# A change to a kernel

A Trainium2 kernel in raw Bass. Each change is traced through the code before it is run; then its result is given, and at the end why.

## The inputs

From the reference program:

~~~python
kernel_name = 'mk_decoder_preln_d1_seqx_r4_195fe3'
~~~

The reference program's inputs, by name, type and shape:

~~~text
x: float32 [16, 128, 1024]
ctx_4096: float32 [16, 128, 1024]
L0_attn_Wq: float32 [1024, 1024]
L0_attn_Wk: float32 [1024, 256]
L0_attn_Wv: float32 [1024, 256]
L0_attn_Wo: float32 [1024, 1024]
L0_ffn_W_res: float32 [16, 1024]
L0_ffn_W_pre: float32 [4, 1024]
L0_ffn_W_post: float32 [4, 1024]
L0_ffn_H_res_base: float32 [4, 4]
L0_ffn_H_pre_base: float32 [4]
L0_ffn_H_post_base: float32 [4]
L0_ffn_gate: float32 [1]
L0_ffn_W_branch: float32 [256, 256]
~~~

## The kernel

This version passes the check below. Parts that the changes do not touch are left out, as marked.

~~~python
from contextlib import ExitStack
import numpy as np
import concourse.bass as bass
from concourse import mybir
P = 128
B = 16
T = 128
D = 1024
KD = D // P
HALF = 512
NH, NKV, HD = 32, 8, 32
GROUP = NH // NKV
# ... lines 13 to 15 left out
LN_EPS = 1e-5
NS = 4
# ... lines 18 to 23 stand in the diff
AT_POST = NS * NS
AT_MEAN = AT_POST + NS
AT_SD = AT_MEAN + 1
FACTS = AT_SD + 1
# ... lines 28 to 34 left out
AX = mybir.AxisListType
def attention_phase(nc, x, wq, wk, wv, wo, ident, causal, rope, x1):
    wo_v = wo.rearrange("(G s j d) n -> G j s d n", G=2, s=STRIPS, j=GROUP)
    with ExitStack() as ctx:
        def sb(name, shape, dt, stack=ctx):
            return stack.enter_context(nc.sbuf_tensor(name, shape, dt))
        def sem(name):
            return ctx.enter_context(nc.semaphore(name))
# ... lines 43 to 79 left out
        ps_qkv = ctx.enter_context(nc.psum_tensor("ps_qkv", [P, 3, HALF], F32))
# ... lines 81 to 119 left out
        block = ctx.enter_context(nc.Block())
# ... lines 121 to 129 left out
        def _(sp):
# ... lines 131 to 134 left out
            def body(b, attend, project, norm, first=False):
                if not attend and project:
                    for k in range(KD):
                        if k >= 2:
                            sp.wait_ge(w_hi_done, k - 1)
                            sp.wait_ge(w_lo_done, k - 1)
                        rows = slice(k * P, (k + 1) * P)
                        st = w_stage[:, k % 2, :]
                        sp.dma_start(st[:, 0:D], wq[rows, :]).then_inc(w_in[k % 2], 16)
                        sp.dma_start(st[:, D:D + KVW], wk[rows, :]).then_inc(w_in[k % 2], 16)
                        sp.dma_start(st[:, D + KVW:QKVW], wv[rows, :]).then_inc(w_in[k % 2], 16)
                if norm and (not isinstance(b, int) or b > -2):
                    sp.wait_ge(xT_ps, 2 * (b + 2))
                    sp.wait_ge(const_in, 48)
                    sp.dma_start(xin[:], x[b + 2]).then_inc(x_in, 16)
                if attend:
                    if first:
                        sp.wait_ge(w_hi_done, KD)
                        sp.wait_ge(w_lo_done, KD)
                        for n in range(2 * KD):
                            if n >= 2:
                                sp.wait_ge(wo_hi_done, n - 1)
                                sp.wait_ge(wo_lo_done, n - 1)
                            c, half = n // 2, n % 2
                            for s in range(STRIPS):
                                sp.dma_start(wo_stage[s * HD:(s + 1) * HD, n % 2, :],
                                             wo_v[c // GROUP, c % GROUP, s, :, half * HALF:(half + 1) * HALF]
                                             ).then_inc(wo_in[n % 2], 16)
                        sp.wait_ge(wo_hi_done, 2 * KD)
                        sp.wait_ge(wo_lo_done, 2 * KD)
                    else:
                        sp.wait_ge(x1_out, 16 * b)
                    sp.wait_ge(const_in, 48)
                    sp.dma_start(xres[:], x[b]).then_inc(xres_in, 16)
                    sp.wait_ge(x1_done, 2 * b + 2)
                    sp.wait_ge(const_in, 48)
                    sp.dma_start(x1[b], xres[:]).then_inc(x1_out, 16)
# ... lines 172 to 174 left out
        def _(pe):
# ... lines 176 to 307 left out
        def _(act):
# ... lines 309 to 362 left out
        def _(dve):
# ... lines 364 to 368 left out
            def body(b, attend, project, norm, first=False):
                c = b + 2
                def norm_stats():
# ... lines 372 to 378 left out
                    nc.vector.tensor_scalar(veps[:], mv[:, 1:2], LN_EPS, None, ALU.add).then_inc(stat_step, 1)
                def norm_apply():
                    dve.wait_ge(rstd_done, c + 1)
                    nc.vector.tensor_scalar(xin[:], xin[:], mv[:, 0:1], rstd[:], ALU.subtract, ALU.mult).then_inc(xn_done, 1)
                def attend_out(G):
                    dve.wait_ge(ah_done, 2 * b + G + 1)
                    nc.vector.tensor_tensor(aT_lo[:, G, :, :], ps_a[:, G, :].rearrange("p (j t) -> p j t", j=GROUP),
                                            aT_hi[:, G, :, :].bitcast(F32), ALU.subtract).then_inc(al_done, 1)
                def x_lo(half):
                    dve.wait_ge(xh_done, 2 * c + half + 1)
                    nc.vector.tensor_tensor(xT_lo[:, 4 * half:4 * half + 4, :], ps_t[:].rearrange("p (k t) -> p k t", k=4),
                                            xT_hi[:, 4 * half:4 * half + 4, :].bitcast(F32),
                                            ALU.subtract).then_inc(xl_done, 1)
                def rope_bank(n):
# ... lines 393 to 396 left out
                    src = ps_qkv[:, n, 0:w].rearrange("p (a c i) -> p a c i", a=a, c=c)
# ... lines 398 to 402 left out
                    for lo, hi in ((0, HD // 2), (HD // 2, 0)):
                        to, of = slice(lo, lo + HD // 2), slice(hi, hi + HD // 2)
# ... lines 405 to 407 left out
                if project and not attend:
                    for k in range(KD):
                        dve.wait_ge(w_hi_done, k + 1)
                        nc.vector.tensor_tensor(w_lo[:, k, :], w_stage[:, k % 2, :], w_hi[:, k, :].bitcast(F32),
                                                ALU.subtract).then_inc(w_lo_done, 1)
                if attend:
                    row_negm(b, 0)
                    row_negm(b, 1)
                    for g in range(NKV):
                        dve.wait_ge(e_done, 8 * b + g + 1)
                        hs = slice(g * GROUP, (g + 1) * GROUP)
                        nc.vector.reciprocal(rl[:, hs], lsum[:, hs]).then_inc(rl_done, 1)
                        if first:
                            for half in range(2):
# ... lines 422 to 424 left out
                                nc.vector.tensor_tensor(wo_lo[:, g, cols], wo_stage[:, half, :],
                                                        wo_hi[:, g, cols].bitcast(F32), ALU.subtract).then_inc(wo_lo_done, 1)
# ... lines 427 to 453 left out
                if attend:
                    dve.wait_ge(xres_in, 16 * (b + 1))
                    for n in range(2):
                        cols = slice(n * HALF, (n + 1) * HALF)
                        dve.wait_ge(o_ps, 2 * b + n + 1)
                        nc.vector.tensor_tensor(xres[:, cols], ps_s[:, n, :], xres[:, cols], ALU.add).then_inc(x1_done, 1)
# ... lines 460 to 462 left out
        def _(pool):
            nc.gpsimd.memset(mhalf[:], -0.5).then_inc(mhalf_set, 1)
            pool.wait_ge(mhalf_set, 1)
            def body(b, attend, project, norm, first=False):
                def norm_rstd():
                    pool.wait_ge(stat_step, 4 * (b + 2) + 4)
                    nc.gpsimd.tensor_tensor(rstd[:], veps[:], mhalf[:], ALU.pow).then_inc(rstd_done, 1)
                if attend:
                    for g in range(NKV):
                        pool.wait_ge(rl_done, 8 * b + g + 1)
                        nc.gpsimd.tensor_tensor(prob[:, g % 3, :, :], prob[:, g % 3, :, :],
                                                rl[:, g * GROUP:(g + 1) * GROUP].rearrange("p (j o) -> p j o", o=1).to_broadcast([P, GROUP, T]),
                                                ALU.mult).then_inc(p_done, 1)
                        if norm and g == 2:
                            norm_rstd()
                elif norm:
                    norm_rstd()
                if project:
                    for n in range(3):
                        at = slice(n * HALF, min((n + 1) * HALF, D + KVW))
# ... lines 483 to 489 stand in the diff
        def sem(name):
            return ctx.enter_context(nc.semaphore("c_" + name))
# ... lines 492 to 564 left out
        x3_done = sem("x3_done"); x3T_ps = sem("x3T_ps"); x3T_done = sem("x3T_done"); lg_ps = sem("lg_ps")
        pool_step = sem("pool_step"); rs_done = sem("rs_done"); h_step = sem("h_step"); he_done = sem("he_done")
# ... lines 567 to 582 stand in the diff
            body(B + 1, 1, near=False, far=False, last=False, tail=True, ahead=False)
        def later(b, first):
            return not isinstance(b, int) or b > first
        def turns(n, par):
            return n // 2 if isinstance(n, int) else (n - par) // 2
        facts_v = facts[:, :, :].rearrange("p (u s) n -> p u s n", s=2)
# ... lines 589 to 591 left out
        def _(sp):
            sp.dma_start(cin[:], ctx_in[0]).then_inc(cin_in, 16)
            sp.dma_start(mats[:], dft).then_inc(const_in, 16)
            sp.dma_start(xin[:], x1[0]).then_inc(x_in, 16)
            sp.dma_start(idf[:], ident).then_inc(const_in, 16)
            sp.dma_start(w24_sb[:], w24).then_inc(const_in, 16)
            sp.dma_start(base_sb[:], base).then_inc(const_in, 16)
            sp.dma_start(wb_sb[:], wb.rearrange("(k p) n -> p k n", k=2)).then_inc(const_in, 16)
            def body(b, par, near, far, last, tail, ahead):
                if tail:
                    sp.wait_ge(y_done, b - 1)
                    sp.dma_start(rows[b - 2], row[par][:]).then_inc(row_out[par], 16)
                if ahead:
                    sp.wait_ge(chi_done, b + 2)
                    sp.wait_ge(clo_done, b + 2)
                    sp.dma_start(cin[:], ctx_in[b + 2]).then_inc(cin_in, 16)
                    sp.wait_ge(xn_done, b + 2)
                    sp.dma_start(xin[:], x1[b + 2]).then_inc(x_in, 16)
                if far:
                    if near or last:
                        if later(b, 0):
                            sp.wait_ge(x2_done, 2 * b)
                    sp.dma_start(xres[:], x1[b]).then_inc(xres_in, 16)
            iterations(sp, body)
            for i in range(2):
                sp.wait_ge(row_out[i], 8 * B)
        @block.tensor
        def _(pe):
# ... lines 620 to 713 left out
        def _(act):
# ... lines 715 to 721 left out
            def normalise(n):
                act.wait_ge(nb2_step, 2 * (n + 1))
# ... lines 724 to 729 stand in the diff
                c = b + 1
                def key_spectrum(i, src):
# ... lines 732 to 734 left out
                    nc.scalar.activation(spec[1 - par][i][:], src, ACT.Copy).then_inc(k_done, 1)
# ... lines 736 to 749 left out
                if last:
                    act.wait_ge(pool_step, PS * (b - 1) + 2)
                    if tail and later(b, 2):
                        act.wait_ge(row_out[1 - par], 16 * turns(b - 1, 1 - par))
                    nc.scalar.activation(row[1 - par][:, 0:D], x2[:], ACT.Identity, bias=nb3[:, 1:2],
# ... lines 755 to 760 stand in the diff
                    for n in range(2):
# ... lines 762 to 769 left out
                if near:
                    act.wait_ge(ntop_done, c + 1)
                    for i in range(KD):
                        nc.scalar.activation(ex[:, i, :], corr[:, i, :], ACT.Exp,
                                             bias=ntop[:, i:i + 1]).then_inc(exp_done, 1)
# ... lines 775 to 780 stand in the diff
                        nc.scalar.activation(spec[1 - par][i][:], src, ACT.Copy).then_inc(v_done, 1)
            iterations(act, body)
        @block.vector
        def _(dve):
            dve.wait_ge(fwd_hi_done, 1)
            nc.vector.tensor_tensor(fwd_lo[:, :, :], mats[:, 0:4, :], fwd_hi[:, :, :].bitcast(F32),
                                    ALU.subtract).then_inc(fwd_lo_done, 1)
            def norm2_stats(n):
# ... lines 789 to 793 left out
                nc.vector.bn_aggr(mv2[:], st2[:, :, :]).then_inc(n2_step, 1)
# ... lines 795 to 800 stand in the diff
                def products():
                    for i, src in enumerate((f_b, f_b, f_c, f_c)):
                        if i % 2 == 0:
                            dve.wait_ge(ws_ps, 2 * b + i // 2 + 1)
                            if i == 0:
                                dve.wait_ge(v_done, 2 * b + 2)
# ... lines 807 to 812 stand in the diff
                        if k == 1:
                            dve.wait_ge(lg_ps, b)
                            dve.wait_ge(rs_done, b)
                            ins = nc.vector.scalar_tensor_tensor(lg[:], logits, rs[:], base_sb[:], ALU.mult, ALU.add)
# ... lines 817 to 820 left out
                        if k == 3:
                            ins = nc.vector.tensor_tensor(hd[:, :, :], pp, hx[:].rearrange("p (a o) -> p a o", o=1).to_broadcast([P, 2, NS]), ALU.subtract)
                        if k == 4:
                            ins = nc.vector.tensor_scalar(fact(m, 1 - par, 0, NS * NS), lg[:, 0:NS * NS], 1.0 / TAU, None, ALU.mult)
                        if k == 5:
                            dve.wait_ge(he_done, b)
                            ins = nc.vector.tensor_reduce(hs[:], he[:, :, :], AX.X, ALU.add)
                        if k == 6:
                            ins = nc.vector.reciprocal(hr[:], hs[:])
                        if k == 7:
                            ins = nc.vector.tensor_scalar(fact(m, 1 - par, AT_POST, NS), he[:, 1, :], hr[:, 1:2], None, ALU.mult)
# ... lines 832 to 837 stand in the diff
                        dve.wait_ge(h_step, HS * m + HS)
                        if later(b, 1):
                            dve.wait_ge(xpT_ps, b - 1)
                        ins = nc.vector.tensor_scalar(xp[:], x, hp[:, 0:1], None, ALU.mult)
                    else:
# ... lines 843 to 848 stand in the diff
                        dve.wait_ge(corr_ps, 2 * c)
                    for i in range(2):
                        dve.wait_ge(k_done, 2 * c + i + 1)
                        nc.vector.tensor_tensor(tq[i][:], f_a, spec[1 - par][i][:], ALU.mult).then_inc(tq_done, 1)
                if far:
                    products()
                if ahead:
                    norm2_stats(b + 2)
                if near:
                    for i in range(KD):
                        if i % 4 == 0:
# ... lines 860 to 869 stand in the diff
                    dve.wait_ge(rest_done, 8 * c + 8)
                    nc.vector.tensor_reduce(ninth[:], rest[:, :, :], AX.X, ALU.max).then_inc(ninth_done, 1)
                if last:
                    h_steps(3, 4)
                if near:
                    dve.wait_ge(ninth_done, c + 1)
                    if far:
                        dve.wait_ge(wT_ps, b + 1)
                    for i in range(KD):
# ... lines 879 to 884 stand in the diff
                if last:
                    h_steps(5, 8)
                    branch_in(0)
                if far:
# ... lines 889 to 891 left out
                for n in range(2):
                    if far:
# ... lines 894 to 899 stand in the diff
                    branch_in(3)
                if far:
# ... lines 902 to 907 stand in the diff
                    nc.vector.memset(pause[:, 3:4], 0.0)
# ... lines 909 to 914 stand in the diff
            for at, value in ((mhalf, -0.5), (one, 1.0), (rms_eps, RMS_EPS), (minus, -1.0)):
                nc.gpsimd.memset(at, value).then_inc(consts_set, 1)
            pool.wait_ge(consts_set, 4)
            TT = nc.gpsimd.tensor_tensor
            def split_context(n, par):
# ... lines 920 to 922 left out
                TT(c_lo[par][:], cin[:], c_hi[par][:].bitcast(F32), ALU.subtract).then_inc(clo_done, 1)
            def norm2(n):
                pool.wait_ge(n2_step, 4 * n + 4)
                TT(rstd2[:], ve2[:], mhalf, ALU.pow).then_inc(rstd2_done, 1)
                pool.wait_ge(rstd2_done, n + 1)
                TT(nb2[:, 0:1], mv2[:, 0:1], rstd2[:], ALU.mult).then_inc(nb2_step, 1)
                pool.wait_ge(nb2_step, 2 * n + 1)
                TT(nb2[:, 1:2], nb2[:, 0:1], minus, ALU.mult).then_inc(nb2_step, 1)
            norm2(0)
            split_context(0, 0)
            def body(b, par, near, far, last, tail, ahead):
                c = b + 1
                if ahead:
                    split_context(b + 2, par)
                    norm2(b + 2)
                if near:
                    pool.wait_ge(wrec_done, c + 1)
                    TT(wgt[:, :, :], wgt[:, :, :], wrec[:].rearrange("p (k o) -> p k o", o=1).to_broadcast([P, KD, T]),
                       ALU.mult).then_inc(w_done, 1)
                if far:
                    def step(k, ins):
                        ins.then_inc(pool_step, 1)
                        pool.wait_ge(pool_step, PS * b + k)
                    pool.wait_ge(n3_step, N3 * b + 4)
                    TT(rstd3[:], ve3[:], mhalf, ALU.pow).then_inc(rstd3_done, 1)
                    pool.wait_ge(rstd3_done, b + 1)
                    step(1, TT(nb3[:, 0:1], mv3[:, 0:1], rstd3[:], ALU.mult))
                    step(2, TT(nb3[:, 1:2], nb3[:, 0:1], minus, ALU.mult))
                    step(3, TT(fact(b, par, AT_SD, 1), ve3[:], rstd3[:], ALU.mult))
                    step(4, TT(fact(b, par, AT_MEAN, 1), mv3[:, 0:1], one, ALU.mult))
                    step(5, TT(ms[:, 0:1], mv3[:, 1:2], rstd3[:], ALU.mult))
                    step(6, TT(ms[:, 1:2], ms[:, 0:1], rstd3[:], ALU.mult))
                    step(7, TT(ms[:, 2:3], ms[:, 1:2], rms_eps, ALU.add))
                    if last:
# ... lines 957 to 989 stand in the diff
            def __init__(self, name, first, to, steps):
                self.first, self.count, self.steps = first, to - first, steps
                self.xr = [sb(f"xr_{name}{i}", [P, ROW]) for i in range(2)]
                self.ot = [sb(f"ot_{name}{i}", [P, D]) for i in range(2)]
                self.row_in = [sem(f"row_in_{name}{i}") for i in range(2)]
                self.stored = [sem(f"stored_{name}{i}") for i in range(2)]
                self.mixed = sem(f"mixed_{name}")
        by_pe, by_dve = Mixer("pe", 0, PE_SEQS, 1), Mixer("dve", PE_SEQS, B, PRODUCTS)
        now = [sb(f"now{i}", [P, NC]) for i in range(2)]
        now_done = sem("now_done")
        mean = [sb(f"mean{i}", [P, 1]) for i in range(2)]
# ... lines 1001 to 1022 stand in the diff
            sp.dma_start(ident_sb[:], ident).then_inc(id_in, 16)
            def bring(m, n, i):
                sp.dma_start(m.xr[i][:], rows[m.first + n]).then_inc(m.row_in[i], 16)
            def keep(m, n, i):
                sp.wait_ge(m.mixed, m.steps * (n + 1))
                sp.wait_ge(gate_in, 16)
                sp.dma_start(out[m.first + n], m.ot[i][:]).then_inc(m.stored[i], 16)
            mixers = (by_pe, by_dve)
# ... lines 1031 to 1038 stand in the diff
                            bring(m, n + 2, n % 2)
            for m in mixers:
                for i in range(2):
                    sp.wait_ge(m.stored[i], 16 * ((m.count + 1 - i) // 2))
        @block.tensor
        def _(pe):
            m = by_pe
            def mix(n, i, first):
                pe.wait_ge(m.row_in[i], turn(n, i) + 16)
                pe.wait_ge(diag_done, n + 1)
                if not first:
                    pe.wait_ge(m.mixed, n - 1)
                for to in range(NS):
                    for j in range(NS + 1):
                        at = NS * to + j if j < NS else N2 + to
# ... lines 1054 to 1157 stand in the diff
                dve.wait_ge(m.row_in[i], turn(n, i) + 16)
                if not first:
# ... lines 1160 to 1162 left out
                for j in range(NS + 1):
                    for to in range(NS):
                        dst = o[:, to * C:(to + 1) * C]
                        if j == 0:
                            r = nc.vector.tensor_scalar(dst, x[:, 0:C], w[:, NS * to:NS * to + 1], w[:, NC - 1:NC], ALU.mult, ALU.add)
                        else:
                            at = NS * to + j if j < NS else N2 + to
# ... lines 1170 to 1181 stand in the diff
                    pool.wait_ge(by_pe.mixed, n - 1)
                at = coef[:, by_pe.first + n, :]
                nc.gpsimd.tensor_tensor(diag[i][:, :, :], ident_sb[:, :].rearrange("p (o t) -> p o t", o=1).to_broadcast([P, PRODUCTS, P]),
# ... lines 1185 to 1191 stand in the diff
    H = T // 2
    even = 2 * np.pi * np.outer(t, f) / T
# ... lines 1194 to 1210 left out
    return np.stack([a, b, ov, ovb, o, c1 / 2, o1, o2, o3, c1, c2], 1).astype(np.float32)
def build(nc, x, ctx, wq, wk, wv, wo, w24, base, wb, gate, ident, causal, rope, dft, out):
# ... lines 1213 to 1221 stand in the diff
    c, s = np.cos(f), np.sin(f)
    cc, ss = np.concatenate([c, c], 1), np.concatenate([-s, s], 1)
# ... lines 1224 to 1235 left out
def laid_out(inputs):
    w = np.concatenate([np.asarray(inputs["L0_ffn_W_" + n]) for n in ("res", "pre", "post")], 0)
    base = np.concatenate([np.asarray(inputs["L0_ffn_H_" + n + "_base"]).reshape(-1) for n in ("res", "pre", "post")])
# ... lines 1239 to 1261 left out
~~~

## The check

Each version is built for the chip and then run in the instruction-level simulator with its race detector on. The run must end, and the outputs must be finite and agree with the reference within bounds. A version can fail by a data race, a semaphore race, a deadlock, NaN or inf, wrong values, a read of memory that it has not written, or a refusal by the build. The simulator fills memory that was never written with NaN and refuses most reads of bytes that still belong to an earlier tile.

## Change 1, to the kernel above

~~~diff
--- before.py
+++ after.py
@@ -18,6 +18,7 @@
 C = D // NS
 NLOG = NS * NS + 2 * NS
 SINKHORN_ITERS = 50
+EARLY = 8
 TAU = 0.1
 RMS_EPS = 1.1920929e-07
 ROW = D + C
@@ -483,7 +484,75 @@
                         pool.wait_ge(rope_done, 3 * (b + 1) + n + 1)
                         nc.gpsimd.tensor_tensor(rc[:, at], rc[:, at], rs[:, at], ALU.add).then_inc(rsum_done, 1)
             iterations(pool, body)
-def autocorrelation_phase(nc, x1, ctx_in, ident, dft, w24, base, wb, facts, rows):
+BLOCK_ITERS = (25, 24)
+assert 1 + sum(BLOCK_ITERS) == SINKHORN_ITERS
+FIRST = 8
+FIRST_LOGS, BLOCK_LOGS = 5, 3
+BASES = [FIRST + sum(3 + 6 * s for s in BLOCK_ITERS[:n]) for n in range(len(BLOCK_ITERS) + 1)]
+class Chain:
+    def __init__(self, nc, ctx, name, z, mat):
+        n = self.n = mat.shape[1]
+        def sb(what, width):
+            return ctx.enter_context(nc.sbuf_tensor(f"{name}_{what}", [P, n, width], F32))
+        self.nc, self.z, self.mat = nc, z, mat
+        self.logm, self.tmp = sb("logm", NS * NS), sb("tmp", NS * NS)
+        self.ra, self.cb, self.red, self.lra, self.lcb = (sb(w, NS) for w in ("ra", "cb", "red", "lra", "lcb"))
+        self.step = ctx.enter_context(nc.semaphore(f"{name}_step"))
+        self.logs = ctx.enter_context(nc.semaphore(f"{name}_logs"))
+    def grid(self, t):
+        return t[:, :, :].rearrange("p b (i j) -> p b i j", i=NS)
+    def turned(self, t):
+        return t[:, :, :].rearrange("p b (i j) -> p b j i", i=NS)
+    def over_j(self, t):
+        return t[:, :, :].rearrange("p b (i o) -> p b i o", o=1).to_broadcast([P, self.n, NS, NS])
+    def over_i(self, t):
+        return t[:, :, :].rearrange("p b (o j) -> p b o j", o=1).to_broadcast([P, self.n, NS, NS])
+    def rows_by(self, dst, src, t, op):
+        return self.nc.vector.tensor_tensor(self.grid(dst), self.grid(src), self.over_j(t), op)
+    def cols_by(self, dst, src, t, op):
+        return self.nc.vector.tensor_tensor(self.grid(dst), self.grid(src), self.over_i(t), op)
+    def row_sums(self, src, op=ALU.add):
+        return self.nc.vector.tensor_reduce(self.red[:, :, :], self.grid(src), AX.X, op)
+    def col_sums(self, src, op=ALU.add):
+        return self.nc.vector.tensor_reduce(self.red[:, :, :], self.turned(src), AX.X, op)
+    def first(self, k):
+        return (lambda: self.row_sums(self.z, ALU.max),
+                lambda: self.rows_by(self.tmp, self.z, self.red, ALU.subtract),
+                lambda: self.row_sums(self.mat),
+                lambda: self.rows_by(self.logm, self.tmp, self.lra, ALU.subtract),
+                lambda: self.col_sums(self.logm, ALU.max),
+                lambda: self.cols_by(self.tmp, self.logm, self.red, ALU.subtract),
+                lambda: self.col_sums(self.mat),
+                lambda: self.cols_by(self.logm, self.tmp, self.lcb, ALU.subtract))[k - 1]()
+    def iteration(self, k):
+        return (lambda: self.cols_by(self.tmp, self.mat, self.cb, ALU.mult),
+                lambda: self.row_sums(self.tmp),
+                lambda: self.nc.vector.reciprocal(self.ra[:, :, :], self.red[:, :, :]),
+                lambda: self.rows_by(self.tmp, self.mat, self.ra, ALU.mult),
+                lambda: self.col_sums(self.tmp),
+                lambda: self.nc.vector.reciprocal(self.cb[:, :, :], self.red[:, :, :]))[k - 1]()
+    def log(self, k):
+        src, dst, func = ((self.tmp, self.mat, ACT.Exp), (self.red, self.lra, ACT.Ln), (self.tmp, self.mat, ACT.Exp),
+                          (self.red, self.lcb, ACT.Ln), (self.logm, self.mat, ACT.Exp))[k - 1] if k <= FIRST_LOGS else (
+                         (self.ra, self.lra, ACT.Ln), (self.cb, self.lcb, ACT.Ln), (self.logm, self.mat, ACT.Exp))[(k - FIRST_LOGS - 1) % BLOCK_LOGS]
+        return self.nc.scalar.activation(dst[:, :, :], src[:, :, :], func)
+def log_after(k):
+    if k <= FIRST_LOGS:
+        return (2, 3, 6, 7, 8)[k - 1]
+    n, i = divmod(k - FIRST_LOGS - 1, BLOCK_LOGS)
+    return BASES[n + 1] - (2, 2, 0)[i]
+def sinkhorn_step(chain, k):
+    if k <= FIRST:
+        return chain.first(k)
+    n = max(i for i, base in enumerate(BASES[:-1]) if k > base)
+    if k == BASES[n] + 1:
+        return chain.nc.vector.memset(chain.cb[:, :, :], 1.0)
+    if k == BASES[n + 1] - 1:
+        return chain.rows_by(chain.logm, chain.logm, chain.lra, ALU.add)
+    if k == BASES[n + 1]:
+        return chain.cols_by(chain.logm, chain.logm, chain.lcb, ALU.add)
+    return chain.iteration((k - BASES[n] - 2) % 6 + 1)
+def autocorrelation_phase(nc, x1, ctx_in, ident, dft, w24, base, wb, facts, early_h, rows):
     with ExitStack() as ctx:
         def sb(name, shape, dt=F32):
             return ctx.enter_context(nc.sbuf_tensor("c_" + name, shape, dt))
@@ -567,16 +636,27 @@
         xp_step = sem("xp_step"); xpT_ps = sem("xpT_ps"); xpT_done = sem("xpT_done"); y_ps = sem("y_ps")
         y_done = sem("y_done")
         N3, PS, HS, XS = 4, 7, 8, 4
+        early = Chain(nc, ctx, "c_early", facts[:, 0:EARLY, 0:NS * NS], early_h)
+        def its(block, n):
+            return BASES[block] + 1 + 6 * n
+        early_steps = {EARLY + 1: (2, 3, 6), EARLY + 2: (6, 7, 8),
+                       EARLY + 3: (8, its(0, 3), its(0, 9)), EARLY + 4: (its(0, 9), its(0, 14), its(0, 20)),
+                       EARLY + 5: (its(0, 20), its(0, 25), BASES[1]), EARLY + 6: (BASES[1], its(1, 5), its(1, 11)),
+                       EARLY + 7: (its(1, 12), its(1, 15), its(1, 19)), EARLY + 8: (its(1, 20), its(1, 21), its(1, 24)),
+                       EARLY + 9: (BASES[2],) * 3}
+        early_logs = {EARLY + 1: ((1,), (2,)), EARLY + 2: ((3,), (4,)), EARLY + 3: ((5,), ()), EARLY + 5: ((), (6, 7, 8)),
+                      EARLY + 9: ((9, 10, 11), ())}
         block = ctx.enter_context(nc.Block())
         def iterations(engine, body):
             body(-1, 1, near=True, far=False, last=False, tail=False, ahead=True)
             body(0, 0, near=True, far=True, last=False, tail=False, ahead=True)
             body(1, 1, near=True, far=True, last=True, tail=False, ahead=True)
             body(2, 0, near=True, far=True, last=True, tail=True, ahead=True)
-            with engine.Fori(0, (B - 6) // 2) as u:
+            with engine.Fori(0, (EARLY - 2) // 2) as u:
                 body(2 * u + 3, 1, near=True, far=True, last=True, tail=True, ahead=True)
                 body(2 * u + 4, 0, near=True, far=True, last=True, tail=True, ahead=True)
-            body(B - 3, 1, near=True, far=True, last=True, tail=True, ahead=True)
+            for b in range(EARLY + 1, B - 2):
+                body(b, b % 2, near=True, far=True, last=True, tail=True, ahead=True)
             body(B - 2, 0, near=True, far=True, last=True, tail=True, ahead=False)
             body(B - 1, 1, near=False, far=True, last=True, tail=True, ahead=False)
             body(B, 0, near=False, far=False, last=True, tail=True, ahead=False)
@@ -724,6 +804,11 @@
                 if later(n, 0):
                     act.wait_ge(q_ps, n)
                 nc.scalar.activation(xn[:], xin[:], ACT.Identity, bias=nb2[:, 1:2], scale=rstd2[:]).then_inc(xn_done, 1)
+            def early_log(b, part):
+                if isinstance(b, int):
+                    for k in early_logs.get(b, ((), ()))[part]:
+                        act.wait_ge(early.step, log_after(k))
+                        early.log(k).then_inc(early.logs, 1)
             split_context(0, 0)
             normalise(0)
             def body(b, par, near, far, last, tail, ahead):
@@ -755,6 +840,7 @@
                                          scale=rstd3[:]).then_inc(x3_done, 1)
                 if ahead:
                     split_context(b + 2, par)
+                early_log(b, 0)
                 if near:
                     if far:
                         act.wait_ge(pick_done, 8 * c)
@@ -775,6 +861,7 @@
                 if last:
                     act.wait_ge(h_step, HS * (b - 1) + 3)
                     nc.scalar.activation(he[:, :, :], hd[:, :, :], ACT.Exp).then_inc(he_done, 1)
+                early_log(b, 1)
                 if near:
                     for i, src in ((2, f_a), (3, f_c)):
                         act.wait_ge(v_ps, 2 * c + i - 1)
@@ -795,6 +882,26 @@
                 dve.wait_ge(n2_step, 4 * n + 3)
                 nc.vector.tensor_scalar(ve2[:], mv2[:, 1:2], LN_EPS, None, ALU.add).then_inc(n2_step, 1)
             norm2_stats(0)
+            issued = [0]
+            def sink(to, most=1000):
+                for k in range(issued[0] + 1, min(to, issued[0] + most) + 1):
+                    if k > 1:
+                        dve.wait_ge(early.step, k - 1)
+                    if k in (3, 4, 7, 8):
+                        dve.wait_ge(early.logs, {3: 1, 4: 2, 7: 3, 8: 4}[k])
+                    for n in range(len(BLOCK_ITERS)):
+                        if k == BASES[n] + 2:
+                            dve.wait_ge(early.logs, FIRST_LOGS + n * BLOCK_LOGS)
+                        if k == BASES[n + 1] - 1:
+                            dve.wait_ge(early.logs, FIRST_LOGS + n * BLOCK_LOGS + 2)
+                    sinkhorn_step(early, k).then_inc(early.step, 1)
+                    issued[0] = k
+            def beside(b, part):
+                if isinstance(b, int) and b > EARLY + 2 and b in early_steps:
+                    sink(early_steps[b][part], 1)
+            def up_to(b, part):
+                if isinstance(b, int) and b in early_steps:
+                    sink(early_steps[b][part])
             def body(b, par, near, far, last, tail, ahead):
                 c = b + 1
                 m = b - 1
@@ -807,6 +914,8 @@
                                 if last:
                                     dve.wait_ge(out_ps, 2 * b)
                         nc.vector.tensor_tensor(tw[i][:], src, spec[par][i][:], ALU.mult).then_inc(tw_done, 1)
+                        if i > 0:
+                            beside(b, 1)
                 def h_steps(first, to):
                     pp = lg[:, NS * NS:NLOG].rearrange("p (a n) -> p a n", a=2)
                     for k in range(first, to + 1):
@@ -832,6 +941,7 @@
                         if k == 8:
                             ins = nc.vector.tensor_scalar(hp[:], he[:, 0, :], hr[:, 0:1], None, ALU.mult)
                         ins.then_inc(h_step, 1)
+                        beside(b, 2)
                 def branch_in(n):
                     x = row[1 - par][:, n * C:(n + 1) * C]
                     if n == 0:
@@ -843,6 +953,8 @@
                         dve.wait_ge(xp_step, XS * m + n)
                         ins = nc.vector.scalar_tensor_tensor(xp[:], x, hp[:, n:n + 1], xp[:], ALU.mult, ALU.add)
                     ins.then_inc(xp_step, 1)
+                    beside(b, 2)
+                up_to(b, 0)
                 if near:
                     dve.wait_ge(q_ps, c + 1)
                     if far:
@@ -860,10 +972,13 @@
                             dve.wait_ge(corr_done, 2 * c + i // 4 + 1)
                             nc.vector.memset(pause[:, i // 4:i // 4 + 1], 0.0)
                         nc.vector.max(top[:, i, :], corr[:, i, :]).then_inc(max_done, 1)
+                        beside(b, 1)
                     dve.wait_ge(max_done, 8 * c + 8)
                     nc.vector.tensor_scalar(ntop[:], top[:, :, 0], -1.0, None, ALU.mult).then_inc(ntop_done, 1)
                     for i in range(KD):
                         nc.vector.match_replace(rest[:, i, :], top[:, i, :], corr[:, i, :], NEG).then_inc(rest_done, 1)
+                        beside(b, 1)
+                up_to(b, 1)
                 if last:
                     h_steps(1, 2)
                 if near:
@@ -879,6 +994,7 @@
                         dve.wait_ge(exp_done, 8 * c + i + 1)
                         nc.vector.scalar_tensor_tensor(wgt[:, i, :], corr[:, i, :], ninth[:, i:i + 1], ex[:, i, :],
                                                        ALU.is_ge, ALU.mult, accum_out=wsum[:, i:i + 1]).then_inc(pick_done, 1)
+                        beside(b, 2)
                 if near:
                     dve.wait_ge(pick_done, 8 * c + 8)
                     nc.vector.reciprocal(wrec[:], wsum[:]).then_inc(wrec_done, 1)
@@ -894,6 +1010,7 @@
                         dve.wait_ge(out_ps, 2 * b + n + 1)
                         cols = slice(n * HALF, (n + 1) * HALF)
                         nc.vector.tensor_tensor(x2[:, cols], p_b[:, n, :], xres[:, cols], ALU.add).then_inc(x2_done, 1)
+                        beside(b, 2)
                     if last:
                         branch_in(n + 1)
                 if last:
@@ -902,6 +1019,7 @@
                     for n in range(2):
                         dve.wait_ge(x2_done, 2 * b + n + 1)
                         nc.vector.bn_stats(st3[:, n, :], x2[:, n * HALF:(n + 1) * HALF]).then_inc(n3_step, 1)
+                        beside(b, 2)
                     dve.wait_ge(n3_step, N3 * b + 2)
                     if last:
                         dve.wait_ge(pool_step, PS * b)
@@ -909,6 +1027,7 @@
                     nc.vector.bn_aggr(mv3[:], st3[:, :, :]).then_inc(n3_step, 1)
                     dve.wait_ge(n3_step, N3 * b + 3)
                     nc.vector.tensor_scalar(ve3[:], mv3[:, 1:2], LN_EPS, None, ALU.add).then_inc(n3_step, 1)
+                up_to(b, 2)
             iterations(dve, body)
         @block.gpsimd
         def _(pool):
@@ -957,33 +1076,26 @@
                         pool.wait_ge(h_step, HS * (b - 1) + 1)
                     TT(rs[:], ms[:, 2:3], mhalf, ALU.pow).then_inc(rs_done, 1)
             iterations(pool, body)
-def mixing_phase(nc, rows, facts, gate, ident, out):
+def mixing_phase(nc, rows, facts, early_h, gate, ident, out):
     with ExitStack() as ctx:
         def sb(name, shape, dt=F32):
             return ctx.enter_context(nc.sbuf_tensor("m_" + name, shape, dt))
         def sem(name):
             return ctx.enter_context(nc.semaphore("m_" + name))
-        PE_SEQS = 8
-        HB = B // 2
+        PE_SEQS = 11
+        HB = (B - EARLY) // 2
         N2 = NS * NS
         NC = N2 + NS + 1
-        logm = sb("logm", [P, B, N2])
-        mat = sb("mat", [P, B, N2])
-        tmp = sb("tmp", [P, B, N2])
-        ra = sb("ra", [P, B, NS])
-        cb = sb("cb", [P, B, NS])
-        red = sb("red", [P, B, NS])
-        lra = sb("lra", [P, B, NS])
-        lcb = sb("lcb", [P, B, NS])
+        late_h = sb("late_h", [P, B - EARLY, N2])
+        chains = [Chain(nc, ctx, f"m_late{h}", facts[:, EARLY + h * HB:EARLY + (h + 1) * HB, 0:N2],
+                        late_h[:, h * HB:(h + 1) * HB, :]) for h in range(2)]
         coef = sb("coef", [P, B, NC])
         gt = sb("gt", [P, 4])
         ones = sb("ones", [P, NC])
         gate_in = sem("gate_in"); g_exp = sem("g_exp")
-        step = [sem(f"step{i}") for i in range(2)]
-        logs = [sem(f"logs{i}") for i in range(2)]
         coef_step = sem("coef_step"); ones_set = sem("ones_set"); id_in = sem("id_in")
         mean_done = sem("mean_done"); diag_done = sem("diag_done"); pe_done = sem("pe_done")
-        COEF_STEPS = 6
+        EARLY_COEFS, LATE_COEFS = 6, 9
         ident_sb = sb("ident_sb", [P, P])
         PRODUCTS = NS * (NS + 1)
         class Mixer:
@@ -1001,22 +1113,17 @@
         diag = [sb(f"diag{i}", [P, PRODUCTS, P]) for i in range(2)]
         p_out = [ctx.enter_context(nc.psum_tensor(f"p_out{i}", [P, D], F32)) for i in range(2)]
         block = ctx.enter_context(nc.Block())
-        SIZES = (17, 16, 16)
         UNROLL = 4
-        assert 1 + sum(SIZES) == SINKHORN_ITERS
-        FIRST = 8
-        BASES = [FIRST + sum(3 + 6 * s for s in SIZES[:n]) for n in range(len(SIZES) + 1)]
-        LFIRST, LBLOCK = 4, 3
         def turn(n, i):
             return 16 * (n // 2) if isinstance(n, int) else 8 * (n - i)
-        def in_turn(engine, m, body):
+        def in_turn(engine, body, count):
             body(0, 0, True)
             body(1, 1, True)
-            with engine.Fori(1, m.count // 2) as u:
+            with engine.Fori(1, count // 2) as u:
                 for i in range(2):
                     body(2 * u + i, i, False)
-            if m.count % 2:
-                body(m.count - 1, 0, False)
+            if count % 2:
+                body(count - 1, 0, False)
         @block.sync
         def _(sp):
             sp.dma_start(gt[:, 0:1], gate).then_inc(gate_in, 16)
@@ -1031,8 +1138,12 @@
             for n in range(2):
                 for m in mixers:
                     bring(m, n, n)
-            for n in range(max(m.count for m in mixers)):
-                for m in mixers:
+            with sp.Fori(0, EARLY // 2) as u:
+                for i in range(2):
+                    keep(by_pe, 2 * u + i, i)
+                    bring(by_pe, 2 * u + i + 2, i)
+            for t in range(max(by_dve.count, by_pe.count - EARLY)):
+                for m, n in ((by_dve, t), (by_pe, EARLY + t)):
                     if n < m.count:
                         keep(m, n, n % 2)
                         if n + 2 < m.count:
@@ -1054,104 +1165,79 @@
                         r = nc.tensor.matmul(p_out[i][:, to * C:(to + 1) * C], diag[i][:, at, :], m.xr[i][:, j * C:(j + 1) * C],
                                              start=j == 0, stop=j == NS)
                 r.then_inc(pe_done, 1)
-            in_turn(pe, by_pe, mix)
+            in_turn(pe, mix, by_pe.count)
         @block.scalar
         def _(act):
             act.wait_ge(gate_in, 16)
             nc.scalar.activation(gt[:, 1:2], gt[:, 0:1], ACT.Exp, scale=-1.0).then_inc(g_exp, 1)
-            def op(h, src, dst, func, after):
-                act.wait_ge(step[h], after)
-                part = slice(h * HB, (h + 1) * HB)
-                nc.scalar.activation(dst[:, part, :], src[:, part, :], func).then_inc(logs[h], 1)
-            for src, dst, func, after in ((tmp, mat, ACT.Exp, 2), (red, lra, ACT.Ln, 3),
-                                          (tmp, mat, ACT.Exp, 6), (red, lcb, ACT.Ln, 7), (logm, mat, ACT.Exp, 8)):
-                for h in range(2):
-                    op(h, src, dst, func, after)
-            for end in BASES[1:]:
-                for src, dst, func, after in ((ra, lra, ACT.Ln, end - 2), (cb, lcb, ACT.Ln, end - 2), (logm, mat, ACT.Exp, end)):
-                    for h in range(2):
-                        op(h, src, dst, func, after)
+            def logs(first, to):
+                for k in range(first, to + 1):
+                    for chain in chains:
+                        act.wait_ge(chain.step, log_after(k))
+                        chain.log(k).then_inc(chain.logs, 1)
             m = by_pe
+            LOGS_AT = (5, EARLY)
             def out_of_psum(n, i, first):
                 act.wait_ge(pe_done, n + 1)
                 act.wait_ge(mean_done, n + 1)
                 if not first:
                     act.wait_ge(m.stored[i], turn(n, i))
                 nc.scalar.activation(m.ot[i][:], p_out[i][:], ACT.Identity, bias=mean[i][:]).then_inc(m.mixed, 1)
-            in_turn(act, by_pe, out_of_psum)
+            logs(1, FIRST_LOGS)
+            for n in range(by_pe.count):
+                if n == LOGS_AT[0]:
+                    logs(FIRST_LOGS + 1, FIRST_LOGS + BLOCK_LOGS)
+                if n == LOGS_AT[1]:
+                    logs(FIRST_LOGS + BLOCK_LOGS + 1, FIRST_LOGS + 2 * BLOCK_LOGS)
+                out_of_psum(n, n % 2, n < 2)
         @block.vector
         def _(dve):
-            def grid(t, h):
-                return t[:, h * HB:(h + 1) * HB, :].rearrange("p b (i j) -> p b i j", i=NS)
-            def turned(t, h):
-                return t[:, h * HB:(h + 1) * HB, :].rearrange("p b (i j) -> p b j i", i=NS)
-            def vec(t, h):
-                return t[:, h * HB:(h + 1) * HB, :]
-            def over_j(t, h):
-                return vec(t, h).rearrange("p b (i o) -> p b i o", o=1).to_broadcast([P, HB, NS, NS])
-            def over_i(t, h):
-                return vec(t, h).rearrange("p b (o j) -> p b o j", o=1).to_broadcast([P, HB, NS, NS])
-            def both(k, fn):
-                for h in range(2):
-                    if not isinstance(k, int) or k > 1:
-                        dve.wait_ge(step[h], k - 1)
-                    fn(h).then_inc(step[h], 1)
-            TT, RED = nc.vector.tensor_tensor, nc.vector.tensor_reduce
-            z = facts[:, :, 0:N2]
-            both(1, lambda h: RED(vec(red, h), grid(z, h), AX.X, ALU.max))
-            both(2, lambda h: TT(grid(tmp, h), grid(z, h), over_j(red, h), ALU.subtract))
-            for h in range(2):
-                dve.wait_ge(logs[h], 1)
-            both(3, lambda h: RED(vec(red, h), grid(mat, h), AX.X, ALU.add))
-            for h in range(2):
-                dve.wait_ge(logs[h], 2)
-            both(4, lambda h: TT(grid(logm, h), grid(tmp, h), over_j(lra, h), ALU.subtract))
-            both(5, lambda h: RED(vec(red, h), turned(logm, h), AX.X, ALU.max))
-            both(6, lambda h: TT(grid(tmp, h), grid(logm, h), over_i(red, h), ALU.subtract))
-            for h in range(2):
-                dve.wait_ge(logs[h], 3)
-            both(7, lambda h: RED(vec(red, h), turned(mat, h), AX.X, ALU.add))
-            for h in range(2):
-                dve.wait_ge(logs[h], 4)
-            both(8, lambda h: TT(grid(logm, h), grid(tmp, h), over_i(lcb, h), ALU.subtract))
-            def iteration(base):
-                both(base + 1, lambda h: TT(grid(tmp, h), grid(mat, h), over_i(cb, h), ALU.mult))
-                both(base + 2, lambda h: RED(vec(red, h), grid(tmp, h), AX.X, ALU.add))
-                both(base + 3, lambda h: nc.vector.reciprocal(vec(ra, h), vec(red, h)))
-                both(base + 4, lambda h: TT(grid(tmp, h), grid(mat, h), over_j(ra, h), ALU.mult))
-                both(base + 5, lambda h: RED(vec(red, h), turned(tmp, h), AX.X, ALU.add))
-                both(base + 6, lambda h: nc.vector.reciprocal(vec(cb, h), vec(red, h)))
-            for n, size in enumerate(SIZES):
-                for h in range(2):
-                    dve.wait_ge(logs[h], LFIRST + 1 + n * LBLOCK)
-                both(BASES[n] + 1, lambda h: nc.vector.memset(vec(cb, h), 1.0))
-                first = BASES[n] + 1
-                for i in range(size % UNROLL):
-                    iteration(first + 6 * i)
-                first += 6 * (size % UNROLL)
-                with dve.Fori(0, size // UNROLL) as t:
-                    for i in range(UNROLL):
-                        iteration(first + 6 * UNROLL * t + 6 * i)
-                for h in range(2):
-                    dve.wait_ge(logs[h], LFIRST + 1 + n * LBLOCK + 2)
-                both(BASES[n + 1] - 1, lambda h: TT(grid(logm, h), grid(logm, h), over_j(lra, h), ALU.add))
-                both(BASES[n + 1], lambda h: TT(grid(logm, h), grid(logm, h), over_i(lcb, h), ALU.add))
-            k = [0]
+            links = [0]
             def link(ins):
-                k[0] += 1
+                links[0] += 1
                 ins.then_inc(coef_step, 1)
-                dve.wait_ge(coef_step, k[0])
-            for h in range(2):
-                dve.wait_ge(logs[h], LFIRST + 1 + len(SIZES) * LBLOCK)
+                dve.wait_ge(coef_step, links[0])
+            def coefficients(h, first, to):
+                link(nc.vector.tensor_scalar(coef[:, first:to, 0:N2], h[:, :, :], gt[:, 3:4], None, ALU.mult))
+                of_self = coef[:, first:to, 0:N2:NS + 1]
+                sd = facts[:, first:to, AT_SD:AT_SD + 1].to_broadcast([P, to - first, NS])
+                link(nc.vector.scalar_tensor_tensor(of_self, of_self, gt[:, 0:1], sd, ALU.add, ALU.add))
+                link(nc.vector.tensor_copy(coef[:, first:to, N2:NC], facts[:, first:to, N2:NC]))
             dve.wait_ge(g_exp, 1)
             link(nc.vector.tensor_scalar(gt[:, 2:3], gt[:, 1:2], 1.0, None, ALU.add))
             link(nc.vector.reciprocal(gt[:, 3:4], gt[:, 2:3]))
             link(nc.vector.tensor_scalar(gt[:, 0:1], gt[:, 3:4], -1.0, 1.0, ALU.mult, ALU.add))
-            link(nc.vector.tensor_scalar(coef[:, :, 0:N2], mat[:, :, :], gt[:, 3:4], None, ALU.mult))
-            of_self = coef[:, :, 0:N2:NS + 1]
-            sd = facts[:, :, AT_SD:AT_SD + 1].to_broadcast([P, B, NS])
-            link(nc.vector.scalar_tensor_tensor(of_self, of_self, gt[:, 0:1], sd, ALU.add, ALU.add))
-            link(nc.vector.tensor_copy(coef[:, :, N2:NC], facts[:, :, N2:NC]))
+            coefficients(early_h, 0, EARLY)
+            def both(k, compute):
+                for chain in chains:
+                    if not isinstance(k, int) or k > 1:
+                        dve.wait_ge(chain.step, k - 1)
+                    compute(chain).then_inc(chain.step, 1)
+            def logs_done(k):
+                for chain in chains:
+                    dve.wait_ge(chain.logs, k)
+            for k in range(1, FIRST + 1):
+                if k in (3, 4, 7, 8):
+                    logs_done({3: 1, 4: 2, 7: 3, 8: 4}[k])
+                both(k, lambda chain: chain.first(k))
+            def iteration(base):
+                for k in range(1, 7):
+                    both(base + k, lambda chain: chain.iteration(k))
+            for n, size in enumerate(BLOCK_ITERS):
+                base = BASES[n] + 1
+                both(base, lambda chain: nc.vector.memset(chain.cb[:, :, :], 1.0))
+                logs_done(FIRST_LOGS + n * BLOCK_LOGS)
+                for i in range(size % UNROLL):
+                    iteration(base + 6 * i)
+                base += 6 * (size % UNROLL)
+                with dve.Fori(0, size // UNROLL) as t:
+                    for i in range(UNROLL):
+                        iteration(base + 6 * UNROLL * t + 6 * i)
+                logs_done(FIRST_LOGS + n * BLOCK_LOGS + 2)
+                both(BASES[n + 1] - 1, lambda chain: chain.rows_by(chain.logm, chain.logm, chain.lra, ALU.add))
+                both(BASES[n + 1], lambda chain: chain.cols_by(chain.logm, chain.logm, chain.lcb, ALU.add))
+            logs_done(FIRST_LOGS + len(BLOCK_ITERS) * BLOCK_LOGS)
+            coefficients(late_h, EARLY, B)
             m = by_dve
             def mix(n, i, first):
                 nc.vector.tensor_copy(now[i][:], coef[:, m.first + n, :]).then_inc(now_done, 1)
@@ -1170,12 +1256,11 @@
                             dve.wait_ge(m.mixed, PRODUCTS * n + 4 * (j - 1) + to + 1)
                             r = nc.vector.scalar_tensor_tensor(dst, x[:, j * C:(j + 1) * C], w[:, at:at + 1], dst, ALU.mult, ALU.add)
                         r.then_inc(m.mixed, 1)
-            in_turn(dve, by_dve, mix)
+            in_turn(dve, mix, by_dve.count)
         @block.gpsimd
         def _(pool):
             nc.gpsimd.memset(ones[:], 1.0).then_inc(ones_set, 1)
             pool.wait_ge(ones_set, 1)
-            pool.wait_ge(coef_step, COEF_STEPS)
             pool.wait_ge(id_in, 16)
             def diagonals(n, i, first):
                 if not first:
@@ -1185,7 +1270,11 @@
                                         at[:, 0:PRODUCTS].rearrange("p (k o) -> p k o", o=1).to_broadcast([P, PRODUCTS, P]),
                                         ALU.mult).then_inc(diag_done, 1)
                 nc.gpsimd.tensor_tensor(mean[i][:], at[:, PRODUCTS:NC], ones[:, 0:1], ALU.mult).then_inc(mean_done, 1)
-            in_turn(pool, by_pe, diagonals)
+            pool.wait_ge(coef_step, EARLY_COEFS)
+            in_turn(pool, diagonals, EARLY)
+            pool.wait_ge(coef_step, LATE_COEFS)
+            for n in range(EARLY, by_pe.count):
+                diagonals(n, n % 2, False)
 def dft_matrices():
     t = np.arange(T, dtype=np.float64)
     f = np.arange(T // 2, dtype=np.float64)
@@ -1213,9 +1302,9 @@
     x1 = nc.dram_tensor("x1", [B, T, D], F32).ap()
     rows = nc.dram_tensor("rows", [B, T, ROW], F32).ap()
     attention_phase(nc, x, wq, wk, wv, wo, ident, causal, rope, x1)
-    with nc.sbuf_tensor("facts", [P, B, FACTS], F32) as facts:
-        autocorrelation_phase(nc, x1, ctx, ident, dft, w24, base, wb, facts, rows)
-        mixing_phase(nc, rows, facts, gate, ident, out)
+    with nc.sbuf_tensor("facts", [P, B, FACTS], F32) as facts, nc.sbuf_tensor("early_h", [P, EARLY, NS * NS], F32) as early_h:
+        autocorrelation_phase(nc, x1, ctx, ident, dft, w24, base, wb, facts, early_h, rows)
+        mixing_phase(nc, rows, facts, early_h, gate, ident, out)
 def rope_tables():
     inv = (1.0 / 500000.0 ** (np.arange(0, HD, 2, dtype=np.float32) / np.float32(HD))).astype(np.float32)
     f = (np.arange(T, dtype=np.float32)[:, None] * inv[None, :]).astype(np.float64)
~~~

### Trace

1. The diff, hunk by hunk.
- Constant `EARLY = 8`.
- `BLOCK_ITERS = (25, 24)`, `BASES`, class `Chain` (buffers logm, tmp, ra, cb, red, lra, lcb; semaphores `step`, `logs`), `log_after`, `sinkhorn_step`; `early_h` becomes an argument.
- `early` chain over `facts[:, 0:8, 0:16]`, tables `early_steps` and `early_logs`, Fori shortened, bodies 9 to 13 unrolled.
- Scalar queue: `early_log` defined, called before the corr copies (part 0) and after the `he` Exp (part 1).
- Vector queue: `sink`, `beside`, `up_to`; `beside` calls in products, `h_steps`, `branch_in`, max, match_replace, pick, x2, bn_stats; `up_to` at three points.
- Mixing phase: `late_h`, two chains of 4 sequences, `PE_SEQS = 11`, coefficients in two parts, sync, scalar and pool loops reshaped.
- `build` allocates `early_h` [128, 8, 16] beside `facts`.

2. Numbers of the chain. `BASES` = 8, 8+3+150 = 161, 161+3+144 = 308. `its(0, n)` = 9 + 6n, so its(0,3) = 27, its(0,9) = 63, its(0,14) = 93, its(0,20) = 129, its(0,25) = 159. `log_after`: logs 1 to 5 follow steps 2, 3, 6, 7, 8; logs 6 and 7 follow 159; log 8 follows 161; logs 9 and 10 follow 306; log 11 follows 308. `sinkhorn_step(161)` tests `k > base` strictly, so n = 0 and the step is the column add. Step 10 gives iteration part 1 and step 159 gives part 6. The step numbering is consistent.

3. Does the unrolling keep every sequence once? The Fori now runs u = 0..2, covering b = 3..8; `range(9, 14)` covers 9..13; then 14, 15, 16, 17. Parities are 9 % 2 = 1 and 10 % 2 = 0, alternating after 8 with par 0. All of -1..17 appears once. Closed.

4. Are the facts of sequences 0..7 written before step 1 reads them? Sequence 7 is written in body 8 (m = 7) by h step k = 4. Body 8's `branch_in(0)` waits `h_step >= HS * m + HS` = 64, later on the same queue, and `up_to(9, 0)` follows. Steps 1 and 2 alone read `self.z`. Later facts writes touch other sequences or other columns. Closed by that wait.

5. Bodies 9 and 10, first trips of the chain. Vector `up_to(9, 0)` issues steps 1 and 2. Scalar part 0 of body 9 issues log 1 after step 2. Vector `up_to(9, 1)` issues step 3 after `logs >= 1`. `beside` is silent because 9 > 10 is false. Scalar part 1 comes after `act.wait_ge(h_step, HS * 8 + 3)`, which the vector queue reaches without any chain wait in between, so log 2 runs. `up_to(9, 2)` then waits `logs >= 2` for step 4 and goes to step 6. Body 10 repeats this with log 3, step 7, log 4, step 8. No cycle here.

6. Body 11, the first with `beside`. Issued is 8. Products offer three places (i = 1, 2, 3): steps 9, 10, 11. Step 10 waits `early.logs >= 5`, and log 5 is in scalar part 0 of body 11, needing step 8, which is done. Could the scalar queue be held before part 0 by something the vector queue does after products, such as the normalisation of b + 2? The call site of `normalise` in the body is in left-out lines, so this place stays undecided. If it passes, eight maxes and eight match_replaces bring the count to 8 + 19 = 27, the target of part 1. Part 2 runs plain iteration steps up to 63, which wait only on `early.step`, incremented by the same queue.

7. Body 12: targets 63, 93, 129. All are iteration steps; no `logs` wait falls in 64..129, since the only ones are at 10, 160, 163 and 307. No stop.

8. Body 13: targets 129, 159, 161. Part 1 raises issued by single steps, then `up_to(13, 1)` calls `sink(159)` with `most=1000`, so issued is 159 whatever came before. The next vector code is `if last: h_steps(1, 2)`, m = 12. For k = 1 the instruction ends with `ins.then_inc(h_step, 1)`, bringing `h_step` to at most 8*12 + 1 = 97. Then `beside(b, 2)` stands at the same indentation, inside the loop over k.

9. What does this `beside(13, 2)` do? 13 > 10 holds and 13 is a key, so it calls `sink(161, 1)`: the range is 160..min(161, 160), one step, k = 160. That equals `BASES[1] - 1`, so `dve.wait_ge(early.logs, FIRST_LOGS + n * BLOCK_LOGS + 2)` is emitted with n = 0: `logs >= 7`. Where are logs 6 and 7 issued? `early_logs[13]` is `((), (6, 7, 8))`, part 1 only.

10. Scalar body 13: before `early_log(b, 1)` stands `if last: act.wait_ge(h_step, HS * (b - 1) + 3)`, which is 96 + 3 = 99, followed by the `he` Exp. Only the vector queue increments `h_step`. Values 98 and 99 come from k = 2 of `h_steps(1, 2)` and k = 3 of `h_steps(3, 4)`, both behind the vector queue's wait for `logs >= 7`. The Trainium skill's architecture overview gives each engine its own instruction stream and lets engines meet only through semaphores, so neither stalled stream can step over its wait.

11. Can another increment release either side? `early.logs` is incremented only in `early_log`, and at body 13 it holds 5 (logs 1 to 5 from bodies 9 to 11). No other call before body 13 part 1 issues logs 6 or 7: `early_logs` has no key 12, and part 0 of 13 is empty. So the vector queue needs 7 with 5 present, and the scalar queue needs 99 with 97 present. The cycle is closed on every schedule.

12. Remaining places, briefly. Within the chain, `tmp`, `red` and `lra` are rewritten only after the log that read them: step 6 after log 1, step 5 after log 2 through step 4's wait. Step 162's memset of `cb` comes after step 160's `logs >= 7`, which covers log 7. Added space is about 1.7 KiB per partition for the chain's buffers and 512 bytes for `early_h`, small. Operands are fp32 in SBUF with broadcasts only along the free dimension, legal on VectorE and ScalarE. In mixing, the early coefficients make 3 + 3 = 6 increments and the late ones bring 9, matching `EARLY_COEFS, LATE_COEFS = 6, 9`. Nothing there precedes body 13 of the previous phase.

13. Weighing. Steps 8 to 11 show a certain wait cycle: vector step 160 waits for scalar logs 6 and 7, which sit behind a wait for h step 3, which sits behind step 160. The unseen place in step 6 could only add an earlier stop of the same kind. No race, bad value or unwritten read was found ahead of it. The forecast is a hang at body 13 of the autocorrelation phase.

Verdict before the run: it deadlocks (chance of passing: 3 in 100).

### Result

The version deadlocked.

~~~text
DeadlockException: Deadlock detected!
simulate(): machine quiescent with 37 timeline(s) still parked — deadlock:
  core 0 I-2499: parked on SemWait { wait: SyncWait { sync_type: semaphore, id: 189, ant_name: Some("c_y_done"), wait_mode: sem_ge_imm, wait_value: Some(13), wait_reg: None }, receive_overhead_ns: 0 }
  core 0 I-3601: parked on SemWait { wait: SyncWait { sync_type: semaphore, id: 156, ant_name: Some("c_v_done"), wait_mode: sem_ge_imm, wait_value: Some(29), wait_reg: None }, receive_overhead_ns: 29 }
  core 0 I-4345: parked on SemWait { wait: SyncWait { sync_type: semaphore, id: 183, ant_name: Some("c_h_step"), wait_mode: sem_ge_imm, wait_value: Some(99), wait_reg: None }, receive_overhead_ns: 8 }
[cut]
~~~

## Trying a fix

Steps 8 to 11 found this fault. The message's `c_h_step` wait for 99 is the scalar wait of body 13, `HS * 12 + 3`; step 160 needs `early.logs` 7 behind it. The cut message omits the vector wait. `beside` after h steps 1 and 2 must go; from 3 on, 99 is signalled.

~~~diff
--- before.py
+++ after.py
@@ -942,5 +942,6 @@
                             ins = nc.vector.tensor_scalar(hp[:], he[:, 0, :], hr[:, 0:1], None, ALU.mult)
                         ins.then_inc(h_step, 1)
-                        beside(b, 2)
+                        if k > 2:
+                            beside(b, 2)
                 def branch_in(n):
                     x = row[1 - par][:, n * C:(n + 1) * C]
~~~

After h step 3 the scalar queue can run the `he` Exp, then logs 6 and 7, since step 159 is already issued; step 160 passes, then 161 frees log 8. Skipped places only defer steps, and each `up_to` still restores the totals. The printed waits for 163 and 307 look satisfiable. The main risk is a hidden second fault in bodies 14 to 17 or in the reshaped mixing phase, neither reached by the failed run. Chance of passing: 86 in 100.

The patched version passed the check.

The pass confirms that the wait cycle is gone. It does not test that edit on a chip. The patch cures the fault and gives up two of the eight places beside the h steps in bodies 11 to 16. Moving `early_log(b, 1)` above the scalar `h_step` wait would likely do too. "must go" is too strong: those calls could stay with target 159. "neither reached" is false: `c_y_done` 13 puts the sync queue in body 14.

## Why change 1 failed

A queue may wait for another engine only after it has issued everything that engine needs to reach the awaited increment. The rule comes from the code's waits. The Trainium skill's debugging-hangs page names an unsatisfiable set of semaphore waits as a usual cause of kernel hangs, so a chip would hang too (not run). Before the change no chain step stood between the h steps, so nothing there waited for a log.

The trace in hindsight. Steps 8 to 11 decided it, and the run of the patched version bears them out.

Step 7 is false in "the only ones are at 10, 160, 163 and 307": `sink` also waits on `early.logs` at 3, 4, 7 and 8. Its conclusion for 64 to 129 stands.

Step 12 is wrong to list `lra` among the buffers that a log reads: the logs only write it, and chain steps 4, 160 and 307 on the vector queue read it. Its chain buffers come to 1,664 bytes per partition, which is 1.6 KiB and not 1.7. Neither point bears on the verdict.

Step 6 left a place open because the call of `normalise` is not printed. The first result settles it: the scalar wait for 99 is body 13's, so body 11 was passed. Step 10's single source for `h_step` rests on printed lines only.

To carry over. When steps of a side chain are slotted between a queue's own instructions, check for each slotted step that waits on another engine whether that engine's increment sits behind a later instruction of the same queue.
